# A change to a kernel

A Trainium2 kernel in raw Bass. Each change is traced through the code before it is run; then its result is given, and at the end why.

## The inputs

From the reference program:

~~~python
kernel_name = 'mk_seq_preln_d1_jaxref_r8_92c32f'
~~~

The reference program's inputs, by name, type and shape:

~~~text
L0_attn_x: float32 [16, 256, 128]
L0_attn_norm_w: float32 [128]
L0_attn_op_w: float32 [128, 128]
L0_attn_op_b: float32 [128]
L0_attn_f_in_w: float32 [514, 64]
L0_attn_f_conv_w: float32 [384, 4]
L0_attn_f_conv_b: float32 [384]
L0_attn_f_dt_bias: float32 [2]
L0_attn_f_A_log: float32 [2]
L0_attn_f_D: float32 [2]
L0_attn_f_gnorm_w: float32 [128]
L0_attn_f_outp_w: float32 [64, 128]
L0_attn_b_in_w: float32 [514, 64]
L0_attn_b_conv_w: float32 [384, 4]
L0_attn_b_conv_b: float32 [384]
L0_attn_b_dt_bias: float32 [2]
L0_attn_b_A_log: float32 [2]
L0_attn_b_D: float32 [2]
L0_attn_b_gnorm_w: float32 [128]
L0_attn_b_outp_w: float32 [64, 128]
L0_ffn_gate_w: float32 [64, 128]
L0_ffn_gate_bias: float32 [64]
L0_ffn_Wg: float32 [64, 88, 128]
L0_ffn_Wu: float32 [64, 88, 128]
L0_ffn_Wd: float32 [64, 128, 88]
L0_ffn_Sg: float32 [176, 128]
L0_ffn_Su: float32 [176, 128]
L0_ffn_Sd: float32 [128, 176]
~~~

## The kernel

This version passes the check below. Parts that the changes do not touch are left out, as marked.

~~~python
from contextlib import ExitStack
import concourse.bass as bass
from concourse import mybir
F32 = mybir.dt.float32
F32R = mybir.dt.float32r
ALU = mybir.AluOpType
ACT = mybir.ActivationFunctionType
X = mybir.AxisListType.X
P = 128
B, L, C = 16, 256, 128
T = B * L
HALF = C // 2
JT = L // P
NT = T // P
NHD = 2
HD = 64
LB = L + P
KCONV = 4
E, I, TOPK, NG, TOPG, SCALE = 64, 88, 8, 8, 4, 2.5
EPG = E // NG
SI = 2 * I
RC = E * I // P
SC = -(-SI // P)
NC = RC + SC
TB = 512
NB = T // TB
BT = TB // P
WCOLS = 3 * NC * P
WSTEP = WCOLS // (2 * B)
LAG = 3
HS = 256
EPS = 1e-5
TAPS = (((3, 2), (1, 0)), ((2, 3), (0, 1)))
LOWEST = -3.0e38
NCOL = 2 * (3 * KCONV + 3) + 7 + 4
CW, CB = (0, 15), (12, 27)
NWS = (30, 31)
NWN = 32
DCOL = (33, 34)
GN = (35, 36)
WDT = 37
ROW_DTB, ROW_ALOG, ROW_OPB, ROW_GB, NROW = 0, 4, 8, 8 + C, 8 + C + E
K_SCAN, K_TRI, NK = 0, LB, LB + NG * NG
def bidirectional_mamba_moe(nc, x_d, cols_d, rows_d, inw_d, mo_d, gwt_d, wall_d, const_d, out_d):
    decay_d = nc.dram_tensor("decay_scratch", (2 * NHD, T), F32, kind="Internal").ap()
    x2_d = nc.dram_tensor("x2_scratch", (T, C), F32, kind="Internal").ap()
    with ExitStack() as ctx:
        def sb(name, shape, dt=F32):
            return ctx.enter_context(nc.sbuf_tensor(name, shape, dt))
        def sem(name):
            return ctx.enter_context(nc.semaphore(name))
        w_hi = sb("w_hi", [P, WCOLS], F32R)
        w_lo = sb("w_lo", [P, WCOLS], F32R)
        w_stage = sb("w_stage", [P, 2, WSTEP])
        x3_hi = [sb(f"x3_hi{i}", [P, TB], F32R) for i in range(2)]
        x3_lo = [sb(f"x3_lo{i}", [P, TB], F32R) for i in range(2)]
        h_hi = [sb(f"h_hi{i}", [P, TB], F32R) for i in range(2)]
        h_lo = [sb(f"h_lo{i}", [P, TB], F32R) for i in range(2)]
        gw_hi = sb("gw_hi", [P, E], F32R)
        gw_lo = sb("gw_lo", [P, E], F32R)
        scan_eye = sb("scan_eye", [P, LB])
        ident = scan_eye[:, 0:P]
# ... lines 63 to 67 left out
        ARENA = 11850
        arena = sb("arena", [P, ARENA])
        used = [0]
        def cut(*shape):
            n = 1
            for s in shape:
                n *= s
            at = used[0]
            used[0] += n
            assert used[0] <= ARENA, used[0]
            v = arena[:, at:at + n]
            if len(shape) == 2:
                return v.rearrange("p (a b) -> p a b", a=shape[0])
            if len(shape) == 3:
                return v.rearrange("p (a b c) -> p a b c", a=shape[0], b=shape[1])
            return v
        cols = cut(NCOL)
        wproj = cut(2, 7, P)
        mo_w = cut(2, P)
        dt_all = cut(NT, 2 * NHD)
        c1 = cut(NT)
# ... lines 89 to 92 left out
        base = [cut(JT, C) for _ in range(2)]
        at_u2 = used[0]
        u2 = cut(JT, 2 * C)
        at_stack = used[0]
        stack = [[cut(L + 4) for _ in range(2)] for _ in range(2)]
        szT1 = cut(L)
        shared = used[0]
        decay = [cut(NHD, LB) for _ in range(2)]
# ... lines 101 to 115 left out
        used[0] = shared
# ... lines 117 to 129 left out
        def x_block(n):
            if n in (4, 5):
                return w_stage[:, n - 4, 0:BT * C].rearrange("p (j c) -> p j c", j=BT)
            at = (n % 6) * BT
            return x_ring[:, at:at + BT, :]
        used[0] = at_u2
        x2t = cut(BT, C)
        used[0] = at_stack
        x3t = cut(BT, C)
        used[0] = shared
        nexp = cut(BT, E)
        scores = cut(BT, E)
# ... lines 142 to 146 left out
        used[0] = at_bT
# ... lines 148 to 151 left out
        used[0] = at_lmask
# ... lines 153 to 156 left out
        used[0] = at_lmask + NHD * LB
        rwp = cut(BT, 2 * E)
        used[0] = mamba_end
        st2 = cut(BT, 6)
        mv2 = cut(BT, 2)
        rs2 = cut(2, BT)
        used[0] = 0
        s_t = [cut(TB) for _ in range(2)]
        a_t = [cut(TB) for _ in range(2)]
        assert used[0] <= at_xt
        used[0] = at_xt
        h0 = cut(TB)
        h1 = cut(TB)
        h_t = [h0, h1]
        assert used[0] <= at_u2
        used[0] = at_stack + TB
        rwb0 = cut(TB)
        used[0] = at_ysqT
        rwb = [rwb0, cut(TB)]
        assert used[0] <= at_lmask
        used[0] = at_xT
        x2T0 = cut(TB)
        assert used[0] <= at_bT
        used[0] = at_xdt
# ... lines 181 to 183 left out
        bank = [ctx.enter_context(nc.psum_tensor(f"bank{i}", [P, 512], F32)) for i in range(8)]
# ... lines 185 to 199 left out
        wT_copied = sem("wT_copied")
# ... lines 201 to 214 left out
        gw_ready = sem("gw_ready")
        x_in = [sem(f"x_in{i}") for i in range(2)]
        decay_in = [sem(f"decay_in{i}") for i in range(2)]
        pads_ready = sem("pads_ready")
        u_ready = sem("u_ready")
        t_ready = sem("t_ready")
        stack_ready = sem("stack_ready")
        proj_ready = sem("proj_ready")
        silu_ready = sem("silu_ready")
# ... lines 224 to 229 left out
        y1_ready = sem("y1_ready")
        y2_ready = sem("y2_ready")
# ... lines 232 to 275 left out
        def sequences(eng, body):
            body(0, 0, 0)
            body(1, 0, 1)
            with eng.Fori(0, B // 2 - 2) as k:
                body(k * 2 + 2, k + 1, 0)
                body(k * 2 + 3, k + 1, 1)
            body(14, 7, 0)
            body(15, 7, 1)
        def blocks(eng, body):
            with eng.Fori(0, NB // 2 - 1) as k:
                body(k * 2, 0, True)
                body(k * 2 + 1, 1, True)
            body(NB - 2, 0, True)
            body(NB - 1, 1, False)
        def x3_bank(n):
            return 0 if isinstance(n, int) and n == 0 else 6
        def logit_bank(n):
            return 1 if isinstance(n, int) and n == 0 else 6
        def last(b, n):
            return isinstance(b, int) and b >= B - n
        def barrier(eng, s):
            eng.sem_inc(s, 1)
            eng.wait_ge(s, 5)
        def bc(ap, axis, n):
            v = ap.unsqueeze(axis)
            shape = list(v.shape)
            shape[axis] = n
            return v.to_broadcast(shape)
        @block.sync
        def _(sp):
            sp.dma_start(cols, cols_d).then_inc(inw_in, 16)
            sp.dma_start(inw, inw_d).then_inc(inw_in, 16)
            x_v = x_d.rearrange("(n p) c -> p n c", p=P)
            for n in range(NB):
# ... lines 310 to 314 left out
                if n == 5:
                    sp.dma_start(rows[:, :], rows_d.partition_broadcast(P).rearrange("p a c -> p (a c)")).then_inc(params_in, 16)
                    sp.dma_start(mo_sb[0:HALF, :, :], mo_d).then_inc(params_in, 16)
                    sp.dma_start(gwt, gwt_d).then_inc(params_in, 16)
                    sp.dma_start(tri[:, :], const_d[:, K_TRI:NK]).then_inc(params_in, 16)
            x_seq = x_d.rearrange("(b j p) c -> p b j c", p=P, j=JT)
            x2_seq = x2_d.rearrange("(b j p) c -> p b j c", p=P, j=JT)
            def load_x(b, par):
                sp.dma_start(xt[par], x_seq[:, bass.ds(b, 1), :, :].rearrange("p o j c -> p (o j) c")).then_inc(x_in[par], 16)
            def load_decay(b, d):
                spans = (((1, 1, L - 1), (L + 1, P + 1, P - 1)), ((0, 0, P - 1), (P, 0, L - 1)))[d]
                for col, t, n in spans:
                    src = decay_d[NHD * d:NHD * d + NHD, bass.ds(b * L + t, n)].partition_broadcast(P)
                    sp.dma_start(decay[d][:, :, col:col + n], src).then_inc(decay_in[d], 16)
            x2_blk = x2_d.rearrange("(n j p) c -> p n j c", p=P, j=BT)
            def load_x2(n):
                sp.dma_start(x2t, x2_blk[:, bass.ds(n, 1), :, :].rearrange("p o j c -> p (o j) c")).then_inc(x2_in, 16)
            def load_w(b, j):
                sp.dma_start(w_stage[:, j, :], wall_d[:, bass.ds(b * (2 * WSTEP) + j * WSTEP, WSTEP)]).then_inc(w_in[j], 16)
# ... lines 334 to 339 left out
            load_w(0, 0)
            load_w(0, 1)
            sp.wait_ge(dec_out, 16 * 2 * NHD)
            sp.wait_ge(pads_ready, 8)
            load_decay(0, 0)
            load_decay(0, 1)
            def body(b, half, par):
                if isinstance(b, int) and b == B - 1:
                    sp.wait_ge(t_ready, B)
                    sp.wait_ge(x2_out[0], 16)
                    sp.wait_ge(x2_out[1], 16)
                    load_x2(0)
                if not (isinstance(b, int) and b == 0):
                    for j in range(2):
                        sp.wait_ge(wlo_ready, b * 2 + j - 1)
                        load_w(b, j)
                if not last(b, 2):
                    sp.wait_ge(base_half, b * 2 + 2)
                    sp.wait_ge(u_ready, b * 2 + 2)
                    load_x(b + 2, par)
                if not last(b, 1):
                    for d in range(2):
                        sp.wait_ge(l_ready, b * 2 + d + 1)
                        load_decay(b + 1, d)
                if not (isinstance(b, int) and b == 0):
                    store_x2(b - 1, 1 - par)
            def store_x2(b, par):
                sp.wait_ge(x2_ready, b * 2 + 2)
                sp.dma_start(x2_seq[:, bass.ds(b, 1), :, :].rearrange("p o j c -> p (o j) c"), base[par]).then_inc(x2_out[par], 16)
# ... lines 369 to 375 left out
            def out_body(n, par, more):
                if more:
                    sp.wait_ge(x2T_ready, n + 1)
                    sp.wait_ge(x3_ready, n * BT + BT)
                    load_x2(n + 1)
                sp.wait_ge(ob_ready, n + 3)
                sp.dma_start(out_blk[:, bass.ds(n, 1), :].rearrange("c o t -> c (o t)"), ob).then_inc(out_sent, 16)
# ... lines 383 to 385 left out
        def _(pool):
# ... lines 387 to 389 left out
            pool.memset(ones[:, :], 1.0).then_inc(init_done, 1)
            pool.memset(eps_t[:, :], EPS).then_inc(init_done, 1)
            for par in range(2):
                pool.memset(stack[par][0][:, 0:3], 0.0).then_inc(pads_ready, 1)
                pool.memset(stack[par][1][:, L - 1:L + 2], 0.0).then_inc(pads_ready, 1)
            pool.wait_ge(init_done, 5)
            for n in range(NB):
                pool.wait_ge(mv_ready, n * BT + BT)
                tokens = x_block(n)
                pool.tensor_tensor(tokens, tokens, bc(mv[:, n * BT:n * BT + BT, 0], 2, C), ALU.subtract).then_inc(centered, 1)
            pool.wait_ge(dt_ready, NB)
            for d, (c0, c1_) in enumerate(((0, L), (P - 1, LB - 1))):
                pool.memset(decay[d][:, :, c0:c0 + 1], 0.0).then_inc(pads_ready, 1)
                pool.memset(decay[d][:, :, c1_:c1_ + 1], 0.0).then_inc(pads_ready, 1)
            def y2(b, d):
                pool.wait_ge(y1_ready, b * 2 + d + 1)
                pool.tensor_tensor(yT[d], yT[d], szT[d], ALU.mult).then_inc(y2_ready, 1)
            def rms_factor(b):
                pool.wait_ge(msq_ready, b + 1)
                pool.tensor_tensor(rms, rms, half_neg[:, 0:2 * JT], ALU.pow).then_inc(rms_ready, 1)
            def rstd2(n):
                pool.wait_ge(mv2_ready, n * BT + BT)
                pool.tensor_tensor(rs2[:, 0, :], mv2[:, :, 1], eps_t[:, :], ALU.add).then_inc(rs2_half, 1)
                pool.wait_ge(rs2_half, n + 1)
                pool.tensor_tensor(rs2[:, 1, :], rs2[:, 0, :], half_neg[:, 0:BT], ALU.pow).then_inc(rs2_ready, 1)
            def low_part(b, j):
                pool.wait_ge(whi_ready, b * 2 + j + 1)
                at = bass.ds(b * (2 * WSTEP) + j * WSTEP, WSTEP)
                pool.tensor_tensor(w_lo[:, at], w_stage[:, j, :], w_hi[:, at].bitcast(F32), ALU.subtract).then_inc(wlo_ready, 1)
            def body(b, half, par):
                start = isinstance(b, int) and b == 0
                if not start:
                    y2(b - 1, 1)
                pool.wait_ge(base_half, b * 2 + 2)
                pool.tensor_tensor(base[par], base[par], bc(rows[:, ROW_OPB:ROW_OPB + C], 1, JT), ALU.add).then_inc(base_ready, 1)
                if isinstance(b, int) and b == B - 1:
                    rstd2(0)
                low_part(b, 0)
                if not start:
                    rms_factor(b - 1)
                low_part(b, 1)
                y2(b, 0)
            sequences(pool, body)
            y2(15, 1)
            rms_factor(15)
            pool.sem_inc(lop_ready, 2)
            pool.wait_ge(rms_ready, B)
            barrier(pool, mamba_over)
            def hidden(q, c):
                pool.wait_ge(a_ready, q + 1)
                pool.wait_ge(s_ready, q + 1)
                pool.wait_ge(lop_ready, q + 1)
                pool.tensor_tensor(h_t[c % 2][:, 0:HS], a_t[c % 2][:, 0:HS], s_t[c % 2][:, 0:HS], ALU.mult).then_inc(hp_ready, 1)
            hidden(0, 0)
            def blk(n, par, more):
                for c in range(NC):
                    q = n * NC + c
                    if more and c == 8:
                        rstd2(n + 1)
                    if more or c + 1 < NC:
                        hidden(q + 1, c + 1)
                    pool.wait_ge(hhi_ready, q + 1)
                    pool.tensor_tensor(h_lo[c % 2][:, 0:HS], h_t[c % 2][:, 0:HS], h_hi[c % 2][:, 0:HS].bitcast(F32), ALU.subtract).then_inc(lop_ready, 1)
            blocks(pool, blk)
        @block.scalar
        def _(act):
            act.wait_ge(inw_in, 32)
            act.wait_ge(init_done, 2)
            for g in range(3):
                for pair in range(2):
                    for s in range(2):
                        k = CW[1] + KCONV * g + TAPS[1][pair][s]
                        act.activation(wnat[:, 1, 2 * g + pair, HALF * s:HALF * s + HALF], inw[:, 1, 1 + g, :],
                                       ACT.Copy, scale=cols[:, k:k + 1])
            act.activation(wnat[:, 1, 6, HALF:P], inw[:, 1, 0, :], ACT.Copy).then_inc(wnat1_ready, 1)
            for i in range(4):
                act.wait_ge(wT_ready, i + 1)
                lo, hi = 4 * i, min(4 * i + 4, 14)
                for m in range(lo, hi):
                    d, s = m // 7, m % 7
                    ins = act.activation(wproj[:, d, s, :], bank[i][:, (m - lo) * P:(m - lo + 1) * P],
                                         ACT.Copy, scale=cols[:, NWS[d]:NWS[d] + 1])
                ins.then_inc(wT_copied, 1)
            for n in range(NB):
                act.wait_ge(xproT_ready, n + 1)
# ... lines 475 to 487 left out
            ins.then_inc(mo_copied, 1)
            act.wait_ge(abs_ready, 1)
            act.activation(sp_e, sp_abs, ACT.Exp, scale=-1.0).then_inc(e_ready, 1)
            act.wait_ge(pads_ready, 4)
            def stacks(b, par):
                act.wait_ge(t_ready, b + 1)
                f, r = stack[par]
                T0, T1 = bank[4][:, 0:L], bank[4][:, L:2 * L]
                act.activation(f[0:HALF, 2:2 + L], T0[0:HALF, :], ACT.Copy).then_inc(stack_ready, 1)
                act.activation(f[HALF:P, 3:3 + L], T0[HALF:P, :], ACT.Copy).then_inc(stack_ready, 1)
                act.activation(r[HALF:P, 0:L], T1[HALF:P, :], ACT.Copy).then_inc(stack_ready, 1)
                act.activation(r[0:HALF, 0:L - 1], T1[0:HALF, 1:L], ACT.Copy).then_inc(stack_ready, 1)
            def silus(b, d):
                start = isinstance(b, int) and b == 0
                if not start:
                    act.wait_ge(y1_ready, b * 2 + d - 1)
                    act.wait_ge(xtok_ready, b * 2 + d - 1)
                    act.wait_ge(g_ready, b * 2 + d - 1)
                    act.wait_ge(y2_ready, b * 2 + d - 1)
                act.wait_ge(proj_ready, b * 4 + 2 * d + 1)
                bias = cols[:, CB[d]:CB[d] + 3]
                p0, p1 = bank[2 * d], bank[2 * d + 1]
                act.activation(xT[d], p0[:, 0:L], ACT.Silu, bias=bias[:, 0:1]).then_inc(silu_ready, 1)
                act.activation(bT[d], p0[:, L:2 * L], ACT.Silu, bias=bias[:, 1:2]).then_inc(silu_ready, 1)
                act.wait_ge(proj_ready, b * 4 + 2 * d + 2)
                act.activation(cT[d], p1[:, 0:L], ACT.Silu, bias=bias[:, 2:3]).then_inc(silu_ready, 1)
                act.activation(szT[d], p1[:, L:2 * L], ACT.Silu).then_inc(silu_ready, 1)
            def squares(b, d):
                act.wait_ge(y2_ready, b * 2 + d + 1)
                if not (isinstance(b, int) and b == 0):
                    act.wait_ge(ssq_ready, b)
                act.activation(ysqT[d], yT[d], ACT.Square).then_inc(ysq_ready, 1)
            def residual(b, half, par):
                if isinstance(b, int) and b == 0:
                    act.wait_ge(norm_ready, 1)
                act.wait_ge(x_in[par], half * 16 + 16)
                if not (isinstance(b, int) and b < 2):
                    act.wait_ge(x2_out[par], half * 16)
                for j in range(JT):
                    act.activation(base[par][:, j, :], xt[par][:, j, :], ACT.Identity, bias=c2[:, bass.ds(b * JT + j, 1)],
                                   scale=c1[:, bass.ds(b * JT + j, 1)]).then_inc(base_half, 1)
            def x3_high(n, par):
                act.wait_ge(x3T_ready, n + 1)
                act.activation(x3_hi[par][:, :], bank[x3_bank(n)][:, :], ACT.Copy).then_inc(x3hi_ready, 1)
            def x2_copy(n, par):
                act.wait_ge(x2T_ready, n + 1)
                if not (isinstance(n, int) and n == 0):
                    act.wait_ge(ob_ready, n + 1)
                act.activation(x2T[par], bank[7][:, :], ACT.Copy).then_inc(x2T_copied, 1)
            def gate_exp(n):
                act.wait_ge(logits_ready, n + 1)
                act.activation(nexp, bank[logit_bank(n)][:, 0:BT * E].rearrange("p (a b) -> p a b", a=BT), ACT.Exp, scale=-1.0).then_inc(nexp_ready, 1)
            def high_part(b, j):
                act.wait_ge(w_in[j], b * 16 + 16)
                act.activation(w_hi[:, bass.ds(b * (2 * WSTEP) + j * WSTEP, WSTEP)], w_stage[:, j, :], ACT.Copy).then_inc(whi_ready, 1)
            stacks(0, 0)
            act.wait_ge(arg_ready, 1)
# ... lines 545 to 547 left out
            def body(b, half, par):
                start = isinstance(b, int) and b == 0
                silus(b, 0)
                if not start:
                    squares(b - 1, 0)
                if not last(b, 1):
                    if not start:
                        act.wait_ge(proj_ready, b * 4)
                    stacks(b + 1, 1 - par)
                if not start:
                    squares(b - 1, 1)
                residual(b, half, par)
                high_part(b, 0)
                silus(b, 1)
                if isinstance(b, int) and b == B - 1:
                    x3_high(0, 0)
                high_part(b, 1)
            sequences(act, body)
            squares(15, 0)
            gate_exp(0)
            squares(15, 1)
            def rw_copy(n, par):
                act.wait_ge(rwT_ready, n + 1)
                act.activation(rwb[par], bank[7][:, :], ACT.Copy).then_inc(rwb_ready, 1)
            def silu(q, c):
                act.wait_ge(gate_ready, q + 1)
                act.activation(s_t[c % 2], bank[c % 2][:, :], ACT.Silu).then_inc(s_ready, 1)
            x2_copy(0, 0)
            silu(0, 0)
# ... lines 577 to 579 left out
            def blk(n, par, more):
                for c in range(NC):
# ... lines 582 to 595 left out
                    act.wait_ge(down_done, q + 1)
                    act.activation(h_hi[c % 2][:, :], h_t[c % 2], ACT.Copy).then_inc(hhi_ready, 1)
            blocks(act, blk)
        @block.vector
        def _(dve):
            links = [0]
            def link(ins):
                links[0] += 1
                ins.then_inc(link_v, 1)
                dve.wait_ge(link_v, links[0])
            factors = mean_rms.rearrange("p n k -> p (n k)")
            def normed(b, half, par):
                dve.wait_ge(x_in[par], half * 16 + 16)
                for j in range(JT):
                    src = bc(xt[par][:, j, :].rearrange("p (d c) -> p d c", d=2), 2, 2)
                    i = b * JT + j
                    dve.tensor_scalar(u2[:, j, :].rearrange("p (d r c) -> p d r c", d=2, r=2), src,
                                      factors[:, bass.ds(i * 2, 1)], factors[:, bass.ds(i * 2 + 1, 1)],
                                      ALU.subtract, ALU.mult).then_inc(u_ready, 1)
            dve.wait_ge(inw_in, 32)
            dve.wait_ge(init_done, 1)
            for g in range(3):
                for pair in range(2):
                    for s in range(2):
                        k = CW[0] + KCONV * g + TAPS[0][pair][s]
                        dve.tensor_scalar(wnat[:, 0, 2 * g + pair, HALF * s:HALF * s + HALF],
                                          inw[:, 0, 1 + g, :], cols[:, k:k + 1], None, ALU.mult)
            dve.tensor_copy(wnat[:, 0, 6, 0:HALF], inw[:, 0, 0, :]).then_inc(wnat_ready, 1)
            dve.tensor_scalar(wdt, cols[:, WDT:WDT + 2 * NHD], cols[:, NWN:NWN + 1], None, ALU.mult).then_inc(wdt_ready, 1)
            for n in range(NB + 1):
                if n < NB:
# ... lines 627 to 634 left out
            mean, var = mv[:, :, 0], mv[:, :, 1]
            link(dve.tensor_scalar(variance[:, 0, :], var, EPS, None, ALU.add))
            dve.scalar_tensor_tensor(variance[:, 1, :], variance[:, 0, :], EPS, var, ALU.mult, ALU.add).then_inc(variance_ready, 1)
            dve.wait_ge(root_ready, 1)
            link(dve.reciprocal(factor, root))
            link(dve.tensor_tensor(newton, factor, factor, ALU.mult))
            link(dve.tensor_tensor(newton, newton, variance, ALU.mult))
# ... lines 642 to 669 left out
            dve.scalar_tensor_tensor(c2, mean, -1.0, factor[:, 0, :], ALU.mult, ALU.mult).then_inc(norm_ready, 1)
            dve.wait_ge(gw_ready, 1)
            dve.tensor_tensor(gw_lo[:, :], gwt, gw_hi[:, :].bitcast(F32), ALU.subtract).then_inc(gw_ready, 1)
            def scan(b, d):
                if not (isinstance(b, int) and b == 0):
                    dve.wait_ge(y_ready, b * 2 + d - 1)
                else:
                    dve.wait_ge(pads_ready, 8)
                dve.wait_ge(decay_in[d], b * 32 + 32)
                way = slice(None, None, 1 if d == 0 else -1)
                for h in range(NHD):
                    ins = dve.tensor_tensor_scan(lmask[d][:, h, way], decay[d][:, h, way], scan_eye[:, way],
                                                 0.0, ALU.mult, ALU.add)
                ins.then_inc(l_ready, 1)
            def xdt_step(b, d):
                dve.wait_ge(xtok_ready, b * 2 + d + 1)
                if not (isinstance(b, int) and b == 0):
                    dve.wait_ge(y_ready, b * 2 + d - 1)
                dtv = dt_all.rearrange("p (b j) h -> p b j h", j=JT)[:, bass.ds(b, 1), :, NHD * d:NHD * d + NHD]
                dtv = dtv.rearrange("p o j h -> p (o j) h")
                dve.tensor_tensor(xdt[d], bank[5][:, 0:L].rearrange("p (j h c) -> p j h c", j=JT, h=NHD),
                                  bc(dtv, 3, HD), ALU.mult).then_inc(xdt_ready, 1)
            def m_step(b, d):
                dve.wait_ge(g_ready, b * 2 + d + 1)
                dve.wait_ge(l_ready, b * 2 + d + 1)
                dve.tensor_tensor(lmask[d], bc(bank[6][:, 0:LB], 1, NHD), lmask[d], ALU.mult).then_inc(m_ready, 1)
            def y1(b, d):
                dve.wait_ge(y_ready, b * 2 + d + 1)
                dve.wait_ge(silu_ready, b * 8 + 4 * d + 1)
                if not (isinstance(b, int) and b == 0):
                    dve.wait_ge(out_ready, b)
                    dve.wait_ge(ysq_ready, b * 2)
                dve.scalar_tensor_tensor(yT[d], xT[d], cols[:, DCOL[d]:DCOL[d] + 1], bank[7][:, 0:L],
                                         ALU.mult, ALU.add).then_inc(y1_ready, 1)
            def mean_square(b):
                dve.wait_ge(ssq_ready, b + 1)
                dve.wait_ge(x2_ready, b * 2)
                dve.tensor_scalar(rms, bank[7][:, L:L + 2 * JT], 1.0 / C, EPS, ALU.mult, ALU.add).then_inc(msq_ready, 1)
            def x2_step(b, par):
                dve.wait_ge(out_ready, b + 1)
                dve.wait_ge(rms_ready, b + 1)
                dve.wait_ge(base_ready, b + 1)
                for d in range(2):
                    for j in range(JT):
                        m = d * JT + j
                        dve.scalar_tensor_tensor(base[par][:, j, :], bank[4][:, m * P:m * P + P], rms[:, m:m + 1],
                                                 base[par][:, j, :], ALU.mult, ALU.add)\
                           .then_inc(x2_half if d == 0 else x2_ready, 1)
                    if d == 0:
                        dve.wait_ge(x2_half, b * 2 + 2)
            ROUTE = 31
# ... lines 721 to 723 left out
                def rlink(k, ins):
                    ins.then_inc(route_link, 1)
                    dve.wait_ge(route_link, r + k)
# ... lines 727 to 785 left out
            def stats2(n, t0, t1):
                if t0 == 0:
                    dve.wait_ge(x2_in, n * 16 + 16)
                for t in range(t0, t1):
                    dve.bn_stats(st2[:, t, :], x2t[:, t, :]).then_inc(stat2_ready, 1)
            def aggr2(n):
                for t in range(BT):
                    dve.bn_aggr(mv2[:, t, :], st2[:, t, :]).then_inc(mv2_ready, 1)
            def x3_step(n, t0, t1):
                if t0 == 0:
                    dve.wait_ge(rs2_ready, n + 1)
                for t in range(t0, t1):
                    dve.tensor_scalar(x3t[:, t, :], x2t[:, t, :], mv2[:, t, 0:1], rs2[:, 1, t:t + 1],
                                      ALU.subtract, ALU.mult).then_inc(x3_ready, 1)
            def x3_low(n, par):
                dve.wait_ge(x3hi_ready, n + 1)
                dve.tensor_tensor(x3_lo[par][:, :], bank[x3_bank(n)][:, :], x3_hi[par][:, :].bitcast(F32), ALU.subtract).then_inc(x3lo_ready, 1)
            dve.wait_ge(t_ready, 1)
            normed(1, 0, 1)
            def body(b, half, par):
                start = isinstance(b, int) and b == 0
                final = isinstance(b, int) and b == B - 1
                scan(b, 0)
                if not start:
                    y1(b - 1, 1)
                scan(b, 1)
                if final:
                    stats2(0, 0, BT)
                xdt_step(b, 0)
                m_step(b, 0)
                if final:
                    dve.wait_ge(stat2_ready, BT)
                    aggr2(0)
                if not start:
                    mean_square(b - 1)
                if final:
                    x3_step(0, 0, BT)
                xdt_step(b, 1)
                m_step(b, 1)
                if final:
                    x3_low(0, 0)
                    y1(b, 0)
                if not start:
                    x2_step(b - 1, 1 - par)
                if not final:
                    y1(b, 0)
                if not last(b, 2):
                    dve.wait_ge(t_ready, b + 2)
                    normed(b + 2, half + 1, par)
            sequences(dve, body)
# ... lines 836 to 846 left out
            def weigh(n, q, c, par):
                dve.wait_ge(up_ready, q + 1)
                if c % NC < RC:
                    if c % NC == 0:
                        dve.wait_ge(rwb_ready, n + 1)
                    dve.tensor_tensor(a_t[c % 2], bank[2 + c % 2][:, :], rwb[par], ALU.mult).then_inc(a_ready, 1)
                else:
                    dve.tensor_copy(a_t[c % 2], bank[2 + c % 2][:, :]).then_inc(a_ready, 1)
            def hidden(q, c):
                dve.wait_ge(a_ready, q + 1)
                dve.wait_ge(s_ready, q + 1)
                dve.wait_ge(lov_ready, q + 1)
                dve.tensor_tensor(h_t[c % 2][:, HS:TB], a_t[c % 2][:, HS:TB], s_t[c % 2][:, HS:TB], ALU.mult).then_inc(hv_ready, 1)
            weigh(0, 0, 0, 0)
            weigh(0, 1, 1, 0)
            hidden(0, 0)
            def step(n, c, par, more):
# ... lines 864 to 879 left out
                dve.wait_ge(hhi_ready, q + 1)
                dve.tensor_tensor(h_lo[c % 2][:, HS:TB], h_t[c % 2][:, HS:TB], h_hi[c % 2][:, HS:TB].bitcast(F32), ALU.subtract).then_inc(lov_ready, 1)
                if more or c + 2 < NC:
                    dve.wait_ge(hp_ready, q + 1)
# ... lines 884 to 889 left out
            def blk(n, par, more):
                for c in range(LAG, NC + LAG if more else NC):
                    step(n, c, par, more)
                dve.wait_ge(down_done, n * NC + NC + 2)
                dve.wait_ge(x2T_copied, n + 1)
                dve.wait_ge(out_sent, n * 16 + 16)
                dve.tensor_tensor(ob, bank[4 + par][:, :], x2T[par], ALU.add).then_inc(ob_ready, 1)
            blocks(dve, blk)
        @block.tensor
        def _(pe):
# ... lines 900 to 927 left out
            def decays_turned():
                pe.wait_ge(dec_ready, 1)
                pe.transpose(bank[7][:, L:L + P], sp_arg, ident).then_inc(decT_ready, 1)
            def tokensT(b):
                pe.wait_ge(u_ready, b * 2 + 2)
                for d in range(2):
                    for j in range(JT):
                        ins = pe.transpose(bank[4][:, d * L + j * P:d * L + j * P + P],
                                           u2[:, j, d * C:d * C + C], ident)
                ins.then_inc(t_ready, 1)
            def proj(b, d, par):
                pe.wait_ge(stack_ready, b * 4 + 4)
                if not (isinstance(b, int) and b == 0):
                    pe.wait_ge(silu_ready, b * 8 + 4 * d - 4)
                elif d == 0:
                    pe.wait_ge(wT_copied, 4)
                s = stack[par][d]
                near, far = (s[:, 2:2 + L], s[:, 0:L]) if d == 0 else (s[:, 0:L], s[:, 2:2 + L])
                for half in range(2):
                    if half == 1 and d == 0 and isinstance(b, int) and b == 0:
                        decays_turned()
                    for g in range(2):
                        w = 2 * half + g
                        o = bank[2 * d + half][:, g * L:g * L + L]
                        if w < 3:
                            pe.matmul(o, wproj[:, d, 2 * w, :], near, start=True, stop=False)
                            ins = pe.matmul(o, wproj[:, d, 2 * w + 1, :], far, start=False, stop=True)
                        else:
                            ins = pe.matmul(o, wproj[:, d, 6, :], near, start=True, stop=True)
                    ins.then_inc(proj_ready, 1)
            def scores_of(b, d):
                pe.wait_ge(silu_ready, b * 8 + 4 * d + 3)
                if d or not (isinstance(b, int) and b == 0):
                    pe.wait_ge(m_ready, b * 2 + d)
                    pe.wait_ge(xdt_ready, b * 2 + d)
                G = bank[6]
                for j in range(JT):
                    ins = pe.transpose(bank[5][:, j * P:j * P + P], xT[d][:, j * P:j * P + P], ident)
                ins.then_inc(xtok_ready, 1)
                if d == 0:
                    pe.matmul(G[:, 0:L], bT[d][:, 0:P], cT[d][:, 0:L], start=True, stop=True)
                    ins = pe.matmul(G[:, L:LB], bT[d][:, P:L], cT[d][:, P:L], start=True, stop=True)
                else:
                    pe.matmul(G[:, 0:P], bT[d][:, 0:P], cT[d][:, 0:P], start=True, stop=True)
                    ins = pe.matmul(G[:, P:LB], bT[d][:, P:L], cT[d][:, 0:L], start=True, stop=True)
                ins.then_inc(g_ready, 1)
            def y_of(b, d):
                pe.wait_ge(m_ready, b * 2 + d + 1)
                pe.wait_ge(xdt_ready, b * 2 + d + 1)
                if d or not (isinstance(b, int) and b == 0):
                    pe.wait_ge(y1_ready, b * 2 + d)
                if not (isinstance(b, int) and b == 0):
                    pe.wait_ge(msq_ready, b)
                for h in range(NHD):
                    o = bank[7][HD * h:HD * h + HD, :]
                    m = lmask[d][:, h, :]
                    src, one, both = (0, 0, P) if d == 0 else (1, P, 0)
                    m0 = m[:, 0:L] if d == 0 else m[:, P:LB]
                    m1 = m[:, L:LB] if d == 0 else m[:, 0:P]
                    pe.matmul(o[:, one:one + P], xdt[d][:, src, h, :], m0[:, one:one + P], start=True, stop=True)
                    pe.matmul(o[:, both:both + P], xdt[d][:, src, h, :], m0[:, both:both + P], start=True, stop=False)
                    ins = pe.matmul(o[:, both:both + P], xdt[d][:, 1 - src, h, :], m1, start=False, stop=True)
                ins.then_inc(y_ready, 1)
            def out_of(b):
# ... lines 992 to 998 left out
                if not (isinstance(b, int) and b == 0):
                    pe.wait_ge(x2_ready, b * 2)
                if not last(b, 2):
                    pe.wait_ge(stack_ready, b * 4 + 12)
                for d in range(2):
                    for j in range(JT):
                        m = d * JT + j
# ... lines 1006 to 1008 left out
            def turn_x2(n):
                pe.wait_ge(x2_in, n * 16 + 16)
                if not (isinstance(n, int) and n == 0):
                    pe.wait_ge(rwb_ready, n)
                for t in range(BT):
                    ins = pe.transpose(bank[7][:, t * P:t * P + P], x2t[:, t, :], ident)
                ins.then_inc(x2T_ready, 1)
            def turn_x3(n):
                pe.wait_ge(x3_ready, n * BT + BT)
                if not (isinstance(n, int) and n == 0):
                    pe.wait_ge(nexp_ready, n)
                for t in range(BT):
                    ins = pe.transpose(bank[x3_bank(n)][:, t * P:t * P + P], x3t[:, t, :], ident)
                ins.then_inc(x3T_ready, 1)
            def logits(n, par):
                pe.wait_ge(x3lo_ready, n + 1)
                pe.wait_ge(gw_ready, 2)
                for t in range(BT):
                    o = bank[logit_bank(n)][:, t * E:t * E + E]
                    hi, lo = x3_hi[par][:, t * P:t * P + P], x3_lo[par][:, t * P:t * P + P]
                    pe.matmul(o, hi, gw_hi[:, :], start=True, stop=False)
                    pe.matmul(o, lo, gw_hi[:, :], start=False, stop=False)
                    ins = pe.matmul(o, hi, gw_lo[:, :], start=False, stop=True)
                ins.then_inc(logits_ready, 1)
            def body(b, half, par):
                start = isinstance(b, int) and b == 0
                proj(b, 0, par)
                if not last(b, 1):
                    if not start:
                        pe.wait_ge(x2_ready, b * 2 - 2)
                    pe.wait_ge(stack_ready, b * 4 + 4)
                    tokensT(b + 1)
                if not start:
                    y_of(b - 1, 1)
                proj(b, 1, par)
                scores_of(b, 0)
                if not start:
                    out_of(b - 1)
                if isinstance(b, int) and b == B - 1:
                    pe.wait_ge(silu_ready, b * 8 + 4)
                    turn_x3(0)
                scores_of(b, 1)
                y_of(b, 0)
# ... lines 1052 to 1057 left out
            def w(kind, c):
                at = (kind * NC + c) * P
                return w_hi[:, at:at + P], w_lo[:, at:at + P]
            def three(o, wk, hi, lo, first, final):
                pe.matmul(o, wk[0], hi, start=first, stop=False)
                pe.matmul(o, wk[1], hi, start=False, stop=False)
                return pe.matmul(o, wk[0], lo, start=False, stop=final)
            def turn_rw(n):
                pe.wait_ge(rwp_ready, n + 1)
                pe.wait_ge(x2T_copied, n + 1)
                for t in range(BT):
                    ins = pe.transpose(bank[7][:, t * P:t * P + P], rwp[:, t, :], ident)
                ins.then_inc(rwT_ready, 1)
            def gate_up(c, odd, par):
                hi, lo = x3_hi[par][:, :], x3_lo[par][:, :]
                three(bank[2 + odd][:, :], w(1, c), hi, lo, True, True).then_inc(up_ready, 1)
                three(bank[odd][:, :], w(0, c), hi, lo, True, True).then_inc(gate_ready, 1)
            pe.wait_ge(whi_ready, 2 * B)
            pe.wait_ge(wlo_ready, 2 * B)
            pe.wait_ge(silu_ready, 8 * B)
            pe.wait_ge(nexp_ready, 1)
            gate_up(0, 0, 0)
# ... lines 1080 to 1109 left out
def kernel(**inputs):
# ... lines 1111 to 1113 left out
    a = {k: np.asarray(v) for k, v in inputs.items()}
    def at(name):
        return a["L0_attn_" + name]
    f32 = np.float32
    cols = np.zeros((P, NCOL), f32)
# ... lines 1119 to 1158 left out
    args = [nc.dram_tensor("in_" + k, v.shape, mybir.dt.from_np(v.dtype), kind="ExternalInput").ap() for k, v in arrays.items()]
    args.append(nc.dram_tensor("out_0", (C, T), F32, kind="ExternalOutput").ap())
# ... lines 1161 to 1164 left out
~~~

## The check

Each version is built for the chip and then run in the instruction-level simulator with its race detector on. The run must end, and the outputs must be finite and agree with the reference within bounds. A version can fail by a data race, a semaphore race, a deadlock, NaN or inf, wrong values, a read of memory that it has not written, or a refusal by the build. The simulator fills memory that was never written with NaN and refuses most reads of bytes that still belong to an earlier tile.

## Change 1, to the kernel above

~~~diff
--- before.py
+++ after.py
@@ -56,6 +56,9 @@
         x3_lo = [sb(f"x3_lo{i}", [P, TB], F32R) for i in range(2)]
         h_hi = [sb(f"h_hi{i}", [P, TB], F32R) for i in range(2)]
         h_lo = [sb(f"h_lo{i}", [P, TB], F32R) for i in range(2)]
+        stack_hi = [[x3_hi[i], h_hi[i]] for i in range(2)]
+        stack_lo = [[x3_lo[i], h_lo[i]] for i in range(2)]
+        wp_hi, wp_lo = (w[:, WCOLS - 14 * P:WCOLS].rearrange("p (d s c) -> p d s c", d=2, s=7) for w in (w_hi, w_lo))
         gw_hi = sb("gw_hi", [P, E], F32R)
         gw_lo = sb("gw_lo", [P, E], F32R)
         scan_eye = sb("scan_eye", [P, LB])
@@ -82,7 +85,6 @@
                 return v.rearrange("p (a b c) -> p a b c", a=shape[0], b=shape[1])
             return v
         cols = cut(NCOL)
-        wproj = cut(2, 7, P)
         mo_w = cut(2, P)
         dt_all = cut(NT, 2 * NHD)
         c1 = cut(NT)
@@ -93,8 +95,6 @@
         base = [cut(JT, C) for _ in range(2)]
         at_u2 = used[0]
         u2 = cut(JT, 2 * C)
-        at_stack = used[0]
-        stack = [[cut(L + 4) for _ in range(2)] for _ in range(2)]
         szT1 = cut(L)
         shared = used[0]
         decay = [cut(NHD, LB) for _ in range(2)]
@@ -134,8 +134,6 @@
             return x_ring[:, at:at + BT, :]
         used[0] = at_u2
         x2t = cut(BT, C)
-        used[0] = at_stack
-        x3t = cut(BT, C)
         used[0] = shared
         nexp = cut(BT, E)
         scores = cut(BT, E)
@@ -157,20 +155,20 @@
         used[0] = at_lmask + NHD * LB
         rwp = cut(BT, 2 * E)
         used[0] = mamba_end
+        x3t = cut(BT, C)
+        s_t = [cut(TB) for _ in range(2)]
+        a_t = [cut(TB) for _ in range(2)]
         st2 = cut(BT, 6)
         mv2 = cut(BT, 2)
         rs2 = cut(2, BT)
         used[0] = 0
-        s_t = [cut(TB) for _ in range(2)]
-        a_t = [cut(TB) for _ in range(2)]
+        rwb0 = cut(TB)
         assert used[0] <= at_xt
         used[0] = at_xt
         h0 = cut(TB)
         h1 = cut(TB)
         h_t = [h0, h1]
         assert used[0] <= at_u2
-        used[0] = at_stack + TB
-        rwb0 = cut(TB)
         used[0] = at_ysqT
         rwb = [rwb0, cut(TB)]
         assert used[0] <= at_lmask
@@ -215,6 +213,8 @@
         gw_ready = sem("gw_ready")
         x_in = [sem(f"x_in{i}") for i in range(2)]
         decay_in = [sem(f"decay_in{i}") for i in range(2)]
+        wplo_ready = sem("wplo_ready")
+        stacklo_ready = sem("stacklo_ready")
         pads_ready = sem("pads_ready")
         u_ready = sem("u_ready")
         t_ready = sem("t_ready")
@@ -340,7 +340,7 @@
             load_w(0, 0)
             load_w(0, 1)
             sp.wait_ge(dec_out, 16 * 2 * NHD)
-            sp.wait_ge(pads_ready, 8)
+            sp.wait_ge(pads_ready, 12)
             load_decay(0, 0)
             load_decay(0, 1)
             def body(b, half, par):
@@ -390,8 +390,9 @@
             pool.memset(ones[:, :], 1.0).then_inc(init_done, 1)
             pool.memset(eps_t[:, :], EPS).then_inc(init_done, 1)
             for par in range(2):
-                pool.memset(stack[par][0][:, 0:3], 0.0).then_inc(pads_ready, 1)
-                pool.memset(stack[par][1][:, L - 1:L + 2], 0.0).then_inc(pads_ready, 1)
+                for part in (stack_hi, stack_lo):
+                    pool.memset(part[par][0][:, 0:3].bitcast(mybir.dt.uint32), 0).then_inc(pads_ready, 1)
+                    pool.memset(part[par][1][:, L - 1:L + 2].bitcast(mybir.dt.uint32), 0).then_inc(pads_ready, 1)
             pool.wait_ge(init_done, 5)
             for n in range(NB):
                 pool.wait_ge(mv_ready, n * BT + BT)
@@ -403,6 +404,7 @@
                 pool.memset(decay[d][:, :, c1_:c1_ + 1], 0.0).then_inc(pads_ready, 1)
             def y2(b, d):
                 pool.wait_ge(y1_ready, b * 2 + d + 1)
+                pool.wait_ge(silu_ready, b * 8 + 4 * d + 4)
                 pool.tensor_tensor(yT[d], yT[d], szT[d], ALU.mult).then_inc(y2_ready, 1)
             def rms_factor(b):
                 pool.wait_ge(msq_ready, b + 1)
@@ -424,14 +426,20 @@
                 pool.tensor_tensor(base[par], base[par], bc(rows[:, ROW_OPB:ROW_OPB + C], 1, JT), ALU.add).then_inc(base_ready, 1)
                 if isinstance(b, int) and b == B - 1:
                     rstd2(0)
-                low_part(b, 0)
+                if not last(b, 2):
+                    low_part(b, 0)
                 if not start:
                     rms_factor(b - 1)
-                low_part(b, 1)
+                if not last(b, 2):
+                    low_part(b, 1)
                 y2(b, 0)
             sequences(pool, body)
             y2(15, 1)
+            low_part(14, 0)
+            low_part(14, 1)
             rms_factor(15)
+            low_part(15, 0)
+            low_part(15, 1)
             pool.sem_inc(lop_ready, 2)
             pool.wait_ge(rms_ready, B)
             barrier(pool, mamba_over)
@@ -467,7 +475,7 @@
                 lo, hi = 4 * i, min(4 * i + 4, 14)
                 for m in range(lo, hi):
                     d, s = m // 7, m % 7
-                    ins = act.activation(wproj[:, d, s, :], bank[i][:, (m - lo) * P:(m - lo + 1) * P],
+                    ins = act.activation(wp_hi[:, d, s, :], bank[i][:, (m - lo) * P:(m - lo + 1) * P],
                                          ACT.Copy, scale=cols[:, NWS[d]:NWS[d] + 1])
                 ins.then_inc(wT_copied, 1)
             for n in range(NB):
@@ -488,10 +496,10 @@
             ins.then_inc(mo_copied, 1)
             act.wait_ge(abs_ready, 1)
             act.activation(sp_e, sp_abs, ACT.Exp, scale=-1.0).then_inc(e_ready, 1)
-            act.wait_ge(pads_ready, 4)
+            act.wait_ge(pads_ready, 8)
             def stacks(b, par):
                 act.wait_ge(t_ready, b + 1)
-                f, r = stack[par]
+                f, r = stack_hi[par]
                 T0, T1 = bank[4][:, 0:L], bank[4][:, L:2 * L]
                 act.activation(f[0:HALF, 2:2 + L], T0[0:HALF, :], ACT.Copy).then_inc(stack_ready, 1)
                 act.activation(f[HALF:P, 3:3 + L], T0[HALF:P, :], ACT.Copy).then_inc(stack_ready, 1)
@@ -557,15 +565,22 @@
                 if not start:
                     squares(b - 1, 1)
                 residual(b, half, par)
-                high_part(b, 0)
+                if not last(b, 2):
+                    high_part(b, 0)
                 silus(b, 1)
                 if isinstance(b, int) and b == B - 1:
                     x3_high(0, 0)
-                high_part(b, 1)
+                    act.wait_ge(proj_ready, 4 * B)
+                    high_part(B - 2, 0)
+                    high_part(B - 2, 1)
+                if not last(b, 2):
+                    high_part(b, 1)
             sequences(act, body)
             squares(15, 0)
             gate_exp(0)
             squares(15, 1)
+            high_part(15, 0)
+            high_part(15, 1)
             def rw_copy(n, par):
                 act.wait_ge(rwT_ready, n + 1)
                 act.activation(rwb[par], bank[7][:, :], ACT.Copy).then_inc(rwb_ready, 1)
@@ -635,6 +650,14 @@
             mean, var = mv[:, :, 0], mv[:, :, 1]
             link(dve.tensor_scalar(variance[:, 0, :], var, EPS, None, ALU.add))
             dve.scalar_tensor_tensor(variance[:, 1, :], variance[:, 0, :], EPS, var, ALU.mult, ALU.add).then_inc(variance_ready, 1)
+            for i in range(4):
+                dve.wait_ge(wT_copied, i + 1)
+                lo, hi = 4 * i, min(4 * i + 4, 14)
+                for m in range(lo, hi):
+                    d, s = m // 7, m % 7
+                    ins = dve.scalar_tensor_tensor(wp_lo[:, d, s, :], bank[i][:, (m - lo) * P:(m - lo + 1) * P], cols[:, NWS[d]:NWS[d] + 1],
+                                                   wp_hi[:, d, s, :].bitcast(F32), ALU.mult, ALU.subtract)
+                ins.then_inc(wplo_ready, 1)
             dve.wait_ge(root_ready, 1)
             link(dve.reciprocal(factor, root))
             link(dve.tensor_tensor(newton, factor, factor, ALU.mult))
@@ -670,11 +693,20 @@
             dve.scalar_tensor_tensor(c2, mean, -1.0, factor[:, 0, :], ALU.mult, ALU.mult).then_inc(norm_ready, 1)
             dve.wait_ge(gw_ready, 1)
             dve.tensor_tensor(gw_lo[:, :], gwt, gw_hi[:, :].bitcast(F32), ALU.subtract).then_inc(gw_ready, 1)
+            def stack_low(b, par):
+                dve.wait_ge(stack_ready, b * 4 + 4)
+                fh, rh = (t[:, :].bitcast(F32) for t in stack_hi[par])
+                f, r = stack_lo[par]
+                T0, T1 = bank[4][:, 0:L], bank[4][:, L:2 * L]
+                dve.tensor_tensor(f[0:HALF, 2:2 + L], T0[0:HALF, :], fh[0:HALF, 2:2 + L], ALU.subtract).then_inc(stacklo_ready, 1)
+                dve.tensor_tensor(f[HALF:P, 3:3 + L], T0[HALF:P, :], fh[HALF:P, 3:3 + L], ALU.subtract).then_inc(stacklo_ready, 1)
+                dve.tensor_tensor(r[HALF:P, 0:L], T1[HALF:P, :], rh[HALF:P, 0:L], ALU.subtract).then_inc(stacklo_ready, 1)
+                dve.tensor_tensor(r[0:HALF, 0:L - 1], T1[0:HALF, 1:L], rh[0:HALF, 0:L - 1], ALU.subtract).then_inc(stacklo_ready, 1)
             def scan(b, d):
                 if not (isinstance(b, int) and b == 0):
                     dve.wait_ge(y_ready, b * 2 + d - 1)
                 else:
-                    dve.wait_ge(pads_ready, 8)
+                    dve.wait_ge(pads_ready, 12)
                 dve.wait_ge(decay_in[d], b * 32 + 32)
                 way = slice(None, None, 1 if d == 0 else -1)
                 for h in range(NHD):
@@ -800,7 +832,7 @@
             def x3_low(n, par):
                 dve.wait_ge(x3hi_ready, n + 1)
                 dve.tensor_tensor(x3_lo[par][:, :], bank[x3_bank(n)][:, :], x3_hi[par][:, :].bitcast(F32), ALU.subtract).then_inc(x3lo_ready, 1)
-            dve.wait_ge(t_ready, 1)
+            stack_low(0, 0)
             normed(1, 0, 1)
             def body(b, half, par):
                 start = isinstance(b, int) and b == 0
@@ -811,6 +843,8 @@
                 scan(b, 1)
                 if final:
                     stats2(0, 0, BT)
+                else:
+                    stack_low(b + 1, 1 - par)
                 xdt_step(b, 0)
                 m_step(b, 0)
                 if final:
@@ -935,25 +969,27 @@
                         ins = pe.transpose(bank[4][:, d * L + j * P:d * L + j * P + P],
                                            u2[:, j, d * C:d * C + C], ident)
                 ins.then_inc(t_ready, 1)
+            def three(o, wk, hi, lo, first, final):
+                pe.matmul(o, wk[0], hi, start=first, stop=False)
+                pe.matmul(o, wk[1], hi, start=False, stop=False)
+                return pe.matmul(o, wk[0], lo, start=False, stop=final)
             def proj(b, d, par):
-                pe.wait_ge(stack_ready, b * 4 + 4)
+                pe.wait_ge(stacklo_ready, b * 4 + 4)
                 if not (isinstance(b, int) and b == 0):
                     pe.wait_ge(silu_ready, b * 8 + 4 * d - 4)
                 elif d == 0:
-                    pe.wait_ge(wT_copied, 4)
-                s = stack[par][d]
-                near, far = (s[:, 2:2 + L], s[:, 0:L]) if d == 0 else (s[:, 0:L], s[:, 2:2 + L])
+                    pe.wait_ge(wplo_ready, 4)
+                hi, lo = stack_hi[par][d], stack_lo[par][d]
+                at_near, at_far = (2, 0) if d == 0 else (0, 2)
                 for half in range(2):
                     if half == 1 and d == 0 and isinstance(b, int) and b == 0:
                         decays_turned()
                     for g in range(2):
                         w = 2 * half + g
                         o = bank[2 * d + half][:, g * L:g * L + L]
-                        if w < 3:
-                            pe.matmul(o, wproj[:, d, 2 * w, :], near, start=True, stop=False)
-                            ins = pe.matmul(o, wproj[:, d, 2 * w + 1, :], far, start=False, stop=True)
-                        else:
-                            ins = pe.matmul(o, wproj[:, d, 6, :], near, start=True, stop=True)
+                        for k, at in ((2 * w, at_near), (2 * w + 1, at_far))[:2 if w < 3 else 1]:
+                            ins = three(o, (wp_hi[:, d, k, :], wp_lo[:, d, k, :]), hi[:, at:at + L], lo[:, at:at + L],
+                                        at == at_near, at == at_far or w == 3)
                     ins.then_inc(proj_ready, 1)
             def scores_of(b, d):
                 pe.wait_ge(silu_ready, b * 8 + 4 * d + 3)
@@ -999,7 +1035,7 @@
                 if not (isinstance(b, int) and b == 0):
                     pe.wait_ge(x2_ready, b * 2)
                 if not last(b, 2):
-                    pe.wait_ge(stack_ready, b * 4 + 12)
+                    pe.wait_ge(stacklo_ready, b * 4 + 12)
                 for d in range(2):
                     for j in range(JT):
                         m = d * JT + j
@@ -1036,7 +1072,7 @@
                 if not last(b, 1):
                     if not start:
                         pe.wait_ge(x2_ready, b * 2 - 2)
-                    pe.wait_ge(stack_ready, b * 4 + 4)
+                    pe.wait_ge(stacklo_ready, b * 4 + 4)
                     tokensT(b + 1)
                 if not start:
                     y_of(b - 1, 1)
@@ -1058,10 +1094,6 @@
             def w(kind, c):
                 at = (kind * NC + c) * P
                 return w_hi[:, at:at + P], w_lo[:, at:at + P]
-            def three(o, wk, hi, lo, first, final):
-                pe.matmul(o, wk[0], hi, start=first, stop=False)
-                pe.matmul(o, wk[1], hi, start=False, stop=False)
-                return pe.matmul(o, wk[0], lo, start=False, stop=final)
             def turn_rw(n):
                 pe.wait_ge(rwp_ready, n + 1)
                 pe.wait_ge(x2T_copied, n + 1)
~~~

### Trace

1. The diff, hunk by hunk.
- New names `stack_hi`, `stack_lo` over `x3_hi/h_hi` and `x3_lo/h_lo`; `wp_hi`, `wp_lo` over the last 1792 columns of `w_hi`, `w_lo`.
- Arena: `wproj`, `stack` removed; `x3t`, `s_t`, `a_t` move past `mamba_end`; `rwb0` moves to column 0.
- Semaphores `wplo_ready`, `stacklo_ready`; `pads_ready` totals 8 to 12 and 4 to 8.
- Pool: eight uint32 memsets, a `silu_ready` wait in `y2`, `low_part` of 14 and 15 postponed.
- ACT: writes `wp_hi` and `stack_hi`; `high_part` of 14 and 15 postponed.
- DVE: builds `wp_lo` from banks 0-3; `stack_low` reads bank 4.
- PE: `proj` uses `three`; three waits become `stacklo_ready`; `three` is defined earlier.

2. Weight overlay. RC = 64*88/128 = 44, SC = 2, NC = 46, WCOLS = 17664, WSTEP = 552. `wp_*` starts at 17664 - 1792 = 15872. Sequence 13 writes 14352 to 15456, below it. Sequence 14, j = 0 writes 15456 to 16008, the first overlap. Postponing 14 and 15 is therefore exact.

3. Is the last projection finished before the overwrite? ACT executes `act.wait_ge(proj_ready, 4 * B)`, i.e. 64, which is `proj(15, 1)`. `high_part(14, 0)` follows. Pool's `low_part(14, 0)` waits `whi_ready` 29, so it is ordered behind the same event. Both overwrites are closed.

4. Does the postponement deadlock with SP? `load_w(14, j)` waits `wlo_ready` 27 and 28, given by `low_part(13, 0)` and `(13, 1)`. `load_w(15, 0)` waits 29, `load_w(15, 1)` waits 30. Those come after pool's `y2(15, 1)`. SP has issued `load_x2(0)` before this stall, so DVE's `stats2(0, 0, BT)` proceeds. `store_x2(14)` sits behind the stall; `residual(15)` needs `x2_out[1]` at 112, seven stores for b = 1 to 13, all earlier.
`y2(15, 1)` needs `y1(15, 1)`, reached through PE, ACT and DVE without that store. ACT supplies whi 29 and 30 in body 15, after `x3_high(0, 0)`, whose chain `x3_ready`, `rs2_ready`, `rstd2(0)` precedes pool's tail. Then SP loads 15, ACT runs `high_part(15)` after `squares(15, 1)`, and pool does `low_part(15)` after `rms_factor(15)`. `msq_ready` 16 needs `squares(15, 1)` through `ssq_ready`. No cycle. Counts end at 32 and 32, as PE waits.

5. Staging reuse. `load_w(15, j)` waits for `low_part(14, j)`, which follows `high_part(14, j)` through `whi_ready`. The w_stage halves are free. Pool's own arrival at the barrier no longer covers its `low_part(15)`, since `rms_ready` comes before it, but PE's `wlo_ready, 2 * B` covers `w_lo`.

6. Pads. Pool does 2 par x 2 parts x 2 = 8 memsets, then 4 decay memsets, total 12. ACT waits 8 and SP and DVE wait 12. f is zeroed at 0:3, then rows 0-63 get 2:258 and rows 64-127 get 3:259; near reads 2:258, far 0:256. r is zeroed at 255:258; rows 64-127 get 0:256 and rows 0-63 get 0:255; far reads 2:258. Every byte is written in both hi and lo. Lo writes on DVE follow `stack_ready`, whose producer waited for the pads. Is a uint32 zero legal as F32R matmul input? Zero has the same bits either way; the Trainium skill does not say whether the builder wants the producer's dtype to be F32R. A small residual risk remains.

7. Stack lifetimes. ACT writes `stack_hi[1-par]` in body b after `proj_ready` b*4, which is `proj(b-1, 1)`. `stack_low(b+1, 1-par)` waits `stack_ready` and inherits it. `x3_high(0, 0)` overwrites `x3_hi[0]`, the d = 0 stack of sequence 14; it follows `silus(15, 1)`, so `proj(14, 0)` is done. `x3_hi[1]`, `h_hi[*]` are written only in the block phase, after gate results from PE, later than `proj(15)`.

8. Bank 4. PE's `tokensT(b+1)` waits `stacklo_ready` b*4+4, i.e. `stack_low(b)` finished. `out_of(b-1)` waits (b-1)*4+12 = b*4+8, i.e. `stack_low(b+1)`, executed by DVE in body b before `xdt_step(b, 0)`. In body 14 this is 64, the final total. `out_of(14)` skips it, already covered. ACT's and DVE's reads of the bank do not meet, because DVE waits for all four copies. The PSUM page's bank × quadrant rule is respected.

9. Can `stack_low(b+1)` stall DVE for ever? It needs `stacks(b+1)`, which needs `t_ready` b+2. `tokensT(b+1)` needs `normed(b+1)` and x2_ready 2b-2, both from DVE body b-1. ACT ahead of it needs `silus(b, 0)` and `squares(b-1, 0)`, which use y1/y2 of (b-1, 0). None waits on DVE after `stack_low`. For b = 0, `stack_low(0, 0)` needs ACT's `stacks(0, 0)`, before ACT's `arg_ready` wait. `normed(1)` lost its `t_ready` wait, but `stack_ready` 4 implies it.

10. `wp_lo`. DVE waits `wT_copied` i+1, reads one PSUM input plus SBUF `wp_hi`, and PE's `proj(0, 0)` waits `wplo_ready` 4. Could preparation reuse banks 0-3 between? The PE preparation lines are left out; the old code placed its `wT_copied, 4` wait at `proj`, consistent with no earlier reuse. ACT produces wT before its xpro loop, so the new DVE waits close no printed cycle.

11. `proj` flags. d = 0, w < 3: near gives start True and stop False, far gives start False and stop True. w = 3 gives both. A second group's `first_mm` clears bits of a completed neighbour only, harmless by the PSUM page. Each of hi·hi, lo·hi, hi·lo is accumulated; the dropped lo·lo product is tiny.

12. Operands of `stack_low`: output, PSUM input and SBUF input share start partition 0 or 64; one PSUM input only, one SBUF tensor. Legal by the Vector page. `fh` is an F32 view of the same words.

13. Arena. 2832 columns are removed and 2560 added past `mamba_end`, so the top falls. `rwb0` needs at_xt >= 512: cols 41, mo_w 256, dt_all 128, c1 32 give 457, then the omitted lines with c2 (32) and perhaps mean_rms. An exact total is unavailable, yet c2 as (P, NT) and mean_rms as (P, NT, 2) would give 553. Its first write is by `rw_copy(0)`, behind `rwT_ready` from PE, after PE's mo_w reads; DVE's route precedes it, and y1(15, 1) precedes out_of(15). `x3t`, `s_t`, `a_t` now have mamba-free space.

14. `y2` wait: silus(b, d) ends at 8b+4d+4, exactly the new number, always earlier in ACT order than anything needing that y2. It makes the `szT` read explicit.

15. Weighing. No printed line fails. The riskiest new access is the overwrite of `wp_hi` by `high_part(14, 0)`, closed by `act.wait_ge(proj_ready, 4 * B)`. Remaining doubt: the omitted preparation use of banks 0-3 and the uint32 pad rule. The forecast is a pass.

Verdict before the run: it passes the check (chance of passing: 85 in 100).

### Result

The version passed the check.

## Why change 1 passed

A near version failed with a data race:

~~~text
RaceCondition: Single-core race (core 0)
READ(arena) without proper synchronization with prior op WRITE(arena) which is Activation instruction #313, but this READ is only synchronized with Activation instructions through #312.
Prior Instruction I-2233 : ACT Activation out=[dt.float32@arena_set+2089:[[11850, 128], [1, 256]]] in=[dt.float32@bank3_set+256:[[512, 128], [1, 256]], 0, 1, 0] func=ActivationFunctionType.Silu  update:S[silu_ready]++1
[cut]
~~~

From that version to this one:

~~~diff
--- before.py
+++ after.py
@@ -405,4 +405,5 @@
             def y2(b, d):
                 pool.wait_ge(y1_ready, b * 2 + d + 1)
+                pool.wait_ge(silu_ready, b * 8 + 4 * d + 4)
                 pool.tensor_tensor(yT[d], yT[d], szT[d], ALU.mult).then_inc(y2_ready, 1)
             def rms_factor(b):
~~~

The place most easily broken is Pool's `y2(b, 1)`, which reads `szT[1]`. The near version's message shows an unordered read after a Silu reading `bank3` at column 256, which is the `szT[d]` write for `d == 1`. The one added line is `pool.wait_ge(silu_ready, b * 8 + 4 * d + 4)`.

The other waits fall short, the strongest by one increment. `y1` asks `silu_ready` only for `b * 8 + 4 * d + 1`, and PE's `scores_of(b, 1)` for 8b+7, while the `szT[1]` write is the increment to 8b+8. "only synchronized ... through #312", with #313 missing, fits that gap.

Before this change Pool was covered indirectly. `low_part(b, 1)` waited `whi_ready`, which ACT raises in `high_part(b, 1)`, after `silus(b, 1)`, and Pool ran it before the next `y2(b, 1)`. Postponing the parts of sequences 14 and 15 removes that cover. For sequence 15 another remains: DVE's `x3_low(0, 0)` waits `x3hi_ready`, which ACT raises after `silus(15, 1)`, and it precedes `y1(15, 1)`.

The message names no sequence. Likely it is `y2(14, 1)`: PE's cover stops at 119, and the wait now asks for 120. For `d == 0`, `scores_of(b, 1)` precedes `y_of(b, 0)` and already covers 8b+4.

The rule comes from the message and the code: a read on another engine needs a wait covering that exact write.

On a chip. No chip run of this version is shown, and a pass in the simulator leaves that open.

The trace in hindsight. Step 14 reached the deciding line and counted it right, but took it only as making the `szT` read explicit. It did not see that postponing `low_part(14, 1)` had removed the cover of `y2(14, 1)`, and step 15 ranked the `wp_hi` overwrite as riskiest instead.

Steps 10 and 13 rested on left-out lines: PE's preparation use of banks 0-3, and the value of `at_xt`, which was guessed at 553. The pass settles for the checker the use of the banks, that `at_xt` is at least 512, and step 6's doubt over uint32 zeros in F32R pads.

To carry over. When work on an engine is postponed, list the waits that move with it and check, for each later read on that engine, which remaining wait covers the exact last write, down to the final increment.
